# A change to a kernel

A Trainium2 kernel in raw Bass. Each change is traced through the code before it is run; then its result is given, and at the end why.

## The inputs

The reference program's inputs, by name, type and shape:

~~~text
x: float32 [16, 128, 1024]
ctx_4096: float32 [16, 128, 1024]
g_xattn: float32 [2]
g_ffn: float32 [2]
L0_xattn_Wq: float32 [128, 128]
L0_xattn_bq: float32 [128]
L0_xattn_Wk: float32 [128, 128]
L0_xattn_bk: float32 [128]
L0_xattn_Wv: float32 [128, 128]
L0_xattn_bv: float32 [128]
L0_xattn_Wo: float32 [128, 128]
L0_xattn_bo: float32 [128]
L0_ffn_gamma: float32 [1024]
L0_ffn_beta: float32 [1024]
L0_ffn_w1: float32 [1024, 1024]
L0_ffn_b1: float32 [1024]
L0_ffn_w3: float32 [1024, 1024]
L0_ffn_b3: float32 [1024]
L1_xattn_Wq: float32 [1024, 1024]
L1_xattn_bq: float32 [1024]
L1_xattn_Wk: float32 [1024, 1024]
L1_xattn_bk: float32 [1024]
L1_xattn_Wv: float32 [1024, 1024]
L1_xattn_bv: float32 [1024]
L1_xattn_interference: float32 [16, 4, 4]
L1_xattn_amp: float32 [1]
L1_xattn_Wo: float32 [1024, 1024]
L1_xattn_bo: float32 [1024]
L1_ffn_gate_w: float32 [2752, 1024]
L1_ffn_up_w: float32 [2752, 1024]
L1_ffn_down_w: float32 [1024, 2752]
L1_ffn_gate_a: float32 [16, 1024]
L1_ffn_gate_b: float32 [2752, 16]
L1_ffn_up_a: float32 [16, 1024]
L1_ffn_up_b: float32 [2752, 16]
L1_ffn_down_a: float32 [16, 2752]
L1_ffn_down_b: float32 [1024, 16]
~~~

## The kernel

This version passes the check below. Parts that the changes do not touch are left out, as marked.

~~~python
from contextlib import ExitStack
import concourse.bass as bass
from concourse import mybir
F32 = mybir.dt.float32
F32R = mybir.dt.float32r
BF16 = mybir.dt.bfloat16
I32 = mybir.dt.int32
ALU = mybir.AluOpType
ACT = mybir.ActivationFunctionType
AX = mybir.AxisListType
P = 128
B = 16
D = 1024
NK = D // P
# ... lines 15 to 19 left out
    def sb(self, name, shape, dt=F32):
        return self.ctx.enter_context(self.nc.sbuf_tensor(f"{self.tag}_{name}", shape, dt))
    def ps(self, name, shape, dt=F32):
        return self.ctx.enter_context(self.nc.psum_tensor(f"{self.tag}_{name}", shape, dt))
    def sem(self, name):
        return self.nc.alloc_semaphore(name=f"{self.tag}_{name}")
# ... lines 26 to 29 left out
def wait_apart(eng, settled, *waits):
    waits = [(sem, value if isinstance(value, int) else eng.to_reg(value)) for sem, value in waits]
    eng.wait_ge(settled, 1)
    for sem, value in waits:
        eng.wait_ge(sem, value)
def window_attention(nc, x_in, ctx_in, gates, wq, wk, wv, wo, bq, bk, bv, bo, x_out):
    H, W = 8, 16
    HD = P // H
    G, NG = 32, P // 32
# ... lines 39 to 43 left out
    XS = 5
# ... lines 45 to 47 left out
        cond = s.sb("cond", [P, 2, D])
# ... lines 49 to 51 left out
        vt = s.sb("vt", [P, NK, P])
# ... lines 53 to 56 left out
        on = s.sb("on", [P, D])
# ... lines 58 to 60 left out
        bias = s.sb("bias", [P, 4])
# ... lines 62 to 64 left out
        ident = s.sb("ident", [P, P])
# ... lines 66 to 75 left out
        mx = s.sb("mx", [P, NK * H])
# ... lines 77 to 85 left out
        S = {n: s.sem(n) for n in names}
        xl = [s.sem(f"xl{i}") for i in range(XS)]
# ... lines 88 to 106 left out
            def store(b):
                sp.wait_ge(S["res"], b + 1)
                sp.dma_start(x_out[b], y[:, :]).then_inc(S["out"], 16)
            def store_values(n):
                sp.wait_ge(S["sbv"], 2 * n + 2)
                if n >= 2:
                    sp.wait_ge(vld[n % 2], 16 * H * (n // 2))
                sp.dma_start(vs[n % 2, PAD:PAD + D, :].rearrange("(k p) c -> p k c", p=P), vt[:, :, :]).then_inc(S["vst"], 16)
# ... lines 115 to 288 left out
                dve.tensor_reduce(mx[:, :], scu, AX.X, ALU.max).then_inc(S["mx"], 1)
            def shift(n):
                dve.wait_ge(S["mx"], n + 1)
                dve.tensor_tensor(scu, scu, mx[:, :].unsqueeze(2).to_broadcast([P, NK * H, W]), ALU.subtract).then_inc(S["sub"], 1)
# ... lines 293 to 303 left out
            def result(b):
                dve.wait_ge(S["wo"], b + 1)
                past(dve, "out", 16 * b)
                dve.scalar_tensor_tensor(out=y[:, :], in0=pvp[:, :], scalar=bias[:, 3:4],
                                         in1=x[:, b % XS, :], op0=ALU.add, op1=ALU.add).then_inc(S["res"], 1)
# ... lines 309 to 420 left out
def layer_norm_steps(nc, dve, S, n, src, st, mv, rstd_ready, tag=""):
# ... lines 422 to 428 left out
def quantized_ffn_queries(nc, x_in, gates, gamma, beta, w1, b1, w3, b3, x_out, wq_in, bq, mixing, amp, q_out):
    QMAX = 127.0
    MAGIC = 1.5 * 2 ** 23
    M = mixing.shape[2]
    NW = 2 * NK
    with ExitStack() as ctx:
# ... lines 435 to 437 left out
        rows = s.sb("rows", [P, 4, D])
        qwh = s.sb("qwh", [P, NK, NK, P], F32R)
        qwl = s.sb("qwl", [P, NK, NK, P], F32R)
        xt = [s.sb(f"xt{i}", [P, 2, NK, 2 * P], F32R) for i in range(2)]
# ... lines 442 to 453 left out
        ident = s.sb("ident", [P, P])
        identb = s.sb("identb", [P, P], BF16)
        ones = s.sb("ones", [P, P])
        diag = s.sb("diag", [P, 2, P])
        gm = s.sb("gm", [P, P // M, M])
        mt = s.sb("mt", [P, NK, M])
        am = s.sb("am", [P, 2])
        braw = s.sb("braw", [P, NK])
        bmix = s.sb("bmix", [P, NK])
# ... lines 463 to 473 left out
        raw = [xn, h, u, r, v]
        NR = len(raw)
        mix = y[:, :].rearrange("p (k g m) -> p k g m", k=NK, m=M)
# ... lines 477 to 481 left out
        gps = s.ps("gps", [P, 2, 512])
# ... lines 483 to 487 left out
        S = {n: s.sem(n) for n in names}
        qo = [s.sem(f"qo{i}") for i in range(2)]
        wld = [s.sem(f"wld{i}") for i in range(NR)]
        qld = [s.sem(f"qld{i}") for i in range(4)]
# ... lines 492 to 508 left out
            def store(b):
                sp.wait_ge(S["res"], b + 1)
                sp.dma_start(x_out[b], y[:, :]).then_inc(S["out"], 16)
            def store_queries(c, m):
                sp.wait_ge(S["ge"], NK * c + 2 * m + 2)
                sp.dma_start(q_out.rearrange("b p n t -> p b n t")[:, 2 * c:2 * c + 2, 2 * m:2 * m + 2, :],
                             yq[m % 2][:, :, :, :]).then_inc(qo[m % 2], 16)
# ... lines 516 to 571 left out
            pool.tensor_copy(identb[:, :], ident[:, :]).then_inc(S["c1"], 1)
# ... lines 573 to 592 left out
            def weights(n):
                i, ob = n // NK, n % NK
                act.wait_ge(S["wt"], n + 1)
                act.copy(wt[:, i, :, P * ob:P * ob + P], tb[:, :, :]).then_inc(S["wte"], 1)
                act.wait_ge(S["dg"], n + 1)
                if i:
                    act.activation(swb[:, 1, P * ob:P * ob + P], sbc[:, n % 2, :], ACT.Copy, scale=g[:, 1:2]).then_inc(S["swb"], 1)
                else:
                    act.copy(swb[:, 0, P * ob:P * ob + P], sbc[:, n % 2, :]).then_inc(S["swb"], 1)
# ... lines 602 to 707 left out
                dve.tensor_tensor(qwl[:, n, :, :], wps[:, :, :], qwh[:, n, :, :], ALU.subtract).then_inc(S["ql"], 1)
            def mixer():
                dve.wait_ge(S["mixl"], 48)
                dve.tensor_scalar(am[:, 1:2], am[:, 0:1], 0.1, None, ALU.mult).then_inc(S["am"], 1)
                dve.wait_ge(S["am"], 1)
                dve.tensor_scalar(mt[:, :, :], mt[:, :, :], am[:, 1:2], None, ALU.mult).then_inc(S["mt"], 1)
# ... lines 714 to 718 left out
                dve.tensor_tensor(mixf, mixf, ident[:, :].unsqueeze(1).to_broadcast([P, NK, P]), ALU.add).then_inc(S["mix"], 1)
# ... lines 720 to 739 left out
                dve.tensor_tensor(x[:, n % 4, :], x[:, n % 4, :], rows[:, 3, :], ALU.add).then_inc(S["xb"], 1)
# ... lines 741 to 769 left out
            def result(n):
                dve.wait_ge(S["mm2"], n + 1)
                dve.wait_ge(S["out"], 16 * n)
                dve.scalar_tensor_tensor(out=y[:, :], in0=ps2[:, :], scalar=sv[:, 0:1], in1=swb[:, 1, :],
                                         op0=ALU.mult, op1=ALU.mult).then_inc(S["t2"], 1)
                dve.wait_ge(S["t2"], n + 1)
                dve.wait_ge(S["xb"], n + 1)
                dve.tensor_tensor(y[:, :], y[:, :], x[:, n % 4, :], ALU.add).then_inc(S["res"], 1)
# ... lines 778 to 852 left out
        def _(pe):
# ... lines 854 to 858 left out
            def weights(n):
                pe.wait_ge(S["wq"], n + 1)
                pe.wait_ge(S["wte"], n)
                turn(xq).then_inc(S["wt"], 1)
                pe.wait_ge(S["dge"], n + 1)
                pe.wait_ge(S["swb"], n)
                pe.matmul(sbc[:, n % 2, :], ones[:, :], diag[:, n % 2, :], start=True, stop=True).then_inc(S["dg"], 1)
# ... lines 866 to 947 left out
                queries(B // 2 - 2, n)
            for a in range(2):
                turn_y(B - 1, a)
# ... lines 951 to 957 stand in the diff
    def flat(rows):
        return rows.rearrange("r n -> (r n)").rearrange("(p c) -> p c", p=P)
    NB = w.shape[0] // P
    M = mixing.shape[2]
    NC = TOK // 512
    with ExitStack() as ctx:
        s = Scope(nc, ctx, tag)
        xh = s.sb("xh", [P, NK, TOK], F32R)
        xl = s.sb("xl", [P, NK, TOK], F32R)
        wraw = early["wraw"]
# ... lines 968 to 974 stand in the diff
        ident = s.sb("ident", [P, P])
        am = s.sb("am", [P, 2])
        braw = s.sb("braw", [P, NB])
# ... lines 978 to 983 stand in the diff
        bps = gps[:, 0, 0:NB]
# ... lines 985 to 994 stand in the diff
            sp.dma_start(am[:, 0:1], everywhere(amp, P)).then_inc(S["consts"], 16)
            sp.dma_start(braw[:, :], bias).then_inc(S["consts"], 16)
            def load_x(n):
                if n >= 2:
                    sp.wait_ge(S["xt"], n - 1)
                sp.dma_start(x[:, n % 2, :], x_in[n]).then_inc(xld[n % 2], 16)
            def load_w(n, i):
                sp.dma_start(wraw[i][:, :], w.rearrange("(o p) n -> o p n", p=P)[n]).then_inc(S["wld"], 16)
            load_x(0)
            load_x(1)
            load_w(0, 0)
            for n in range(2, 8):
                load_x(n)
            sp.wait_ge(S["wld"], 16)
# ... lines 1009 to 1036 stand in the diff
            pool.memset(ident[:, :], 0.0).then_inc(S["c1"], 1)
            pool.wait_ge(S["c1"], 1)
            pool.affine_select(out=ident[:, :], in_=ident[:, :], compare_op=ALU.not_equal, fill=1.0, base=0,
                               pattern=[[-1, P]], channel_multiplier=1)
            pool.affine_select(out=gm[:, :, :], in_=gm[:, :, :], compare_op=ALU.is_ge, fill=0.0, base=0,
                               pattern=[[-M, P // M], [0, M]], channel_multiplier=1).then_inc(S["c1"], 1)
# ... lines 1043 to 1048 stand in the diff
                act.dma_start(factors[:, at:at + width], flat(a)).then_inc(S["factors"], 16)
            def high(c):
                for n in range(4 * c, 4 * c + 4):
                    act.wait_ge(S["xt"], n + 1)
                    act.copy(xh[:, :, P * n:P * n + P], turned(n).rearrange("p (k t) -> p k t", t=P)).then_inc(S["xth"], 1)
            def weights(n, i):
                act.wait_ge(S["wp"], n + 1)
# ... lines 1056 to 1069 stand in the diff
            act.copy(bmix[:, :], bps).then_inc(S["bm"], 1)
            act.wait_ge(S["bm"], 1)
            for c in range(NC):
                if c + 1 < NC:
                    high(c + 1)
                if c == 2:
# ... lines 1076 to 1093 stand in the diff
            dve.wait_ge(S["c1"], 3)
            dve.tensor_scalar(am[:, 1:2], am[:, 0:1], 0.1, None, ALU.mult).then_inc(S["am"], 1)
            dve.wait_ge(S["am"], 1)
            dve.tensor_scalar(mt[:, :, :], mt[:, :, :], am[:, 1:2], None, ALU.mult).then_inc(S["mt"], 1)
            dve.wait_ge(S["mt"], 1)
            for k in range(NK):
                dve.tensor_tensor(mix[:, k, :, :], gm[:, :, :], mt[:, k, :].unsqueeze(1).to_broadcast([P, P // M, M]),
                                  ALU.mult).then_inc(S["mg"], 1)
            dve.wait_ge(S["mg"], NK)
            dve.tensor_tensor(mix[:, :, :, :].rearrange("p k g m -> p k (g m)"), mix[:, :, :, :].rearrange("p k g m -> p k (g m)"),
                              ident[:, :].unsqueeze(1).to_broadcast([P, NK, P]), ALU.add).then_inc(S["mix"], 1)
            def rest(c):
                for n in range(4 * c, 4 * c + 4):
                    dve.wait_ge(S["xth"], n + 1)
                    dve.tensor_tensor(xl[:, :, P * n:P * n + P], turned(n).rearrange("p (k t) -> p k t", t=P),
                                      xh[:, :, P * n:P * n + P], ALU.subtract).then_inc(S["xtl"], 1)
# ... lines 1110 to 1125 stand in the diff
            def turn(n):
                pe.wait_ge(xld[n % 2], 16 * (n // 2) + 16)
                if n >= 2:
                    pe.wait_ge(S["xtl"], n - 1 if n < 13 else n)
                for k in range(NK):
                    m = pe.transpose(turned(n)[:, P * k:P * k + P], x[:, n % 2, P * k:P * k + P], ident[:, :])
                m.then_inc(S["xt"], 1)
            def weights(n, i):
                pe.wait_ge(S["wld"], 16 * n + 16)
                pe.wait_ge(S["wl"], n)
                for k in range(NK):
# ... lines 1137 to 1143 stand in the diff
                    if first:
                        pe.wait_ge(S["xtl"], 4 * c + 4)
                        if c == 0:
# ... lines 1147 to 1152 stand in the diff
                        if first and c < NC - 1 and k % 2 == 0:
                            turn(4 * c + 4 + k // 2)
                        for a, (l, r) in enumerate(((wh, xh), (wh, xl), (wl, xh))):
                            m = pe.matmul(gps[:, c, :], l[i][:, k, :], r[:, k, 512 * c:512 * c + 512],
                                          start=(k == 0 and a == 0), stop=(k == NK - 1 and a == 2))
                    m.then_inc(S["g"], 1)
# ... lines 1159 to 1161 left out
            pe.wait_ge(S["mix"], 1)
            weights(0, 0)
            turn(3)
            for n in range(NB):
# ... lines 1166 to 1188 stand in the diff
    VW = 32
    SCALE = HD ** -0.5
    TURN, ATTEND, BACK = 2, 3, 4
    EVENTS = list("SSSSSSOSWSV")
    RING = len(EVENTS)
    WO_AT = {2: 4, 3: 5, 6: 6, 7: 7}
    with ExitStack() as ctx:
# ... lines 1196 to 1206 stand in the diff
        on = [s.sb(f"on{i}", [P, D]) for i in range(2)]
        oh = s.sb("oh", [P, NK, P], F32R)
        ol = s.sb("ol", [P, NK, P], F32R)
        x, xb, y, yn = early["wo"]
        st = s.sb("st", [P, 2, 6])
        mv = s.sb("mv", [P, 2])
        half = s.sb("half", [P, 1])
        rstd = s.sb("rstd", [P, 1])
# ... lines 1215 to 1221 stand in the diff
        tps = s.ps("tps", [P, U, P])
# ... lines 1223 to 1231 stand in the diff
                c, out = 0, []
                for ev in EVENTS:
                    if not (first and ev in "OW") and not (last and ev == "V"):
# ... lines 1235 to 1237 left out
            before = [("V", 0, 1)] if first else [(ev, c, 1) for ev, c, _ in events(False, False)]
            own = events(first, last)
            every = before + own
            for k, (ev, c, _) in enumerate(own):
                at = k + len(before) - 2
# ... lines 1243 to 1256 left out
        LAST = RING - 1
        def batches(eng, body):
# ... lines 1259 to 1261 left out
            with eng.Fori(1, (B - 2) // 2) as j:
                body(2 * j + 1, 1, False, False)
                body(2 * j + 2, 0, False, False)
            body(B - 1, 1, False, True)
        def lagging(b, c, lag):
# ... lines 1267 to 1283 stand in the diff
            sp.wait_ge(S["wowl"], 5)
            sp.dma_start(x[:, :], x_in[0]).then_inc(S["xl"], 16)
# ... lines 1286 to 1344 stand in the diff
                pool.wait_ge(S["aggr"], 2 * n + 2)
                pool.tensor_tensor(rstd[:, :], mv[:, 1:2], half[:, :], ALU.pow).then_inc(S["rstd"], 1)
            def residual(n):
                pool.wait_ge(S["xl"], 16 * n + 16)
                pool.wait_ge(S["gbo"], 1)
                if isinstance(n, int) and n == 0:
                    pool.wait_ge(S["wowl"], NK)
                pool.wait_ge(S["res"], n)
                pool.tensor_tensor(xb[:, :], x[:, :], gbo[:, :], ALU.add).then_inc(S["xb"], 1)
            batches(pool, body)
# ... lines 1355 to 1358 left out
        def _(act):
# ... lines 1360 to 1377 left out
            def body(b, par, first, last):
                for ev, c, k, holder in schedule(first, last):
# ... lines 1380 to 1393 left out
                    if ev == "O":
                        act.wait_ge(S["ov"], b)
                        act.copy(oh[:, :, :], ring[:, slot_of(par == 0, k), :, :]).then_inc(S["oh"], 1)
            batches(act, body)
# ... lines 1398 to 1401 left out
                evac_pv(n - NK + k - ATTEND, k - ATTEND)
            act.wait_ge(S["ov"], B)
            act.copy(oh[:, :, :], ring[:, LAST % 2, :, :]).then_inc(S["oh"], 1)
# ... lines 1405 to 1411 stand in the diff
                                         in1=woh[:, k, :], op0=ALU.mult, op1=ALU.subtract).then_inc(S["wowl"], 1)
            for k in range(4):
                wo_low(k)
            dve.wait_ge(S["ones"], 4)
            def values(par, sl, n):
                dve.wait_ge(S["vt"], n + 1)
                if not isinstance(n, int) or n >= 2:
                    dve.wait_ge(S["pv"], NK * (n - 1))
# ... lines 1420 to 1437 left out
                dve.tensor_tensor(ol[:, :, :], ring[:, sl, :, :], oh[:, :, :], ALU.subtract).then_inc(S["ol"], 1)
            def result(n, sl):
                dve.wait_ge(S["w"], n + 1)
                dve.wait_ge(S["xb"], n + 1)
                dve.wait_ge(S["out"], 16 * n)
                dve.tensor_tensor(y[:, :], rflat[:, sl, :], xb[:, :], ALU.add).then_inc(S["res"], 1)
# ... lines 1444 to 1447 left out
            def body(b, par, first, last):
                for ev, c, k, holder in schedule(first, last):
                    sl = slot_of(par == 0, k)
# ... lines 1451 to 1453 left out
                        dve.tensor_reduce(mx[:, c % 2, :], ring[:, sl, :, :], AX.X, ALU.max).then_inc(S["mx"], 1)
# ... lines 1455 to 1480 left out
            result(B - 1, (LAST + 1) % 2)
            dve.wait_ge(S["res"], B)
            norm_rows(B - 1)
        @block.tensor
# ... lines 1485 to 1502 stand in the diff
                pe.wait_ge(S["te"], i)
                for u in range(U):
                    m = pe.transpose(tps[:, u, :], e[:, c % 4, u, :], ident[:, :])
                m.then_inc(S["t"], 1)
            def attend(i, par, c, b):
                if c == 0:
                    pe.wait_ge(S["vaf"], b + 1)
                pe.wait_ge(S["te"], i + 1)
                pe.wait_ge(S["pve"], i)
# ... lines 1512 to 1536 left out
            def body(b, par, first, last):
                for ev, c, k, holder in schedule(first, last):
                    sl = slot_of(par == 0, k)
# ... lines 1540 to 1569 left out
def swiglu_ffn(nc, x_in, norm_in, gates, gate_wt, up_wt, down_wt, gate_a, up_a, gate_b, up_b, down_a, down_b, out):
    HID = gate_wt.shape[1]
    NF = -(-HID // P)
    LAST = NF - 1
    REST = HID - LAST * P
    NC = TOK // 512
# ... lines 1576 to 1582 left out
    with ExitStack() as ctx:
        s = Scope(nc, ctx, "g")
        base = -(-nc.sbuf_base // 32) * 32
        ctx.enter_context(nc.sbuf_tensor("g_arena", [P, LAST * SLOT + D], F32R))
        def at(name, slot, shape):
# ... lines 1588 to 1592 left out
        sl = [at(f"sl{i}", 21 + i * 0.1875, [P, 3, P]) for i in range(2)]
# ... lines 1594 to 1597 left out
        raw = [s.sb(f"raw{m}", [P, D]) for m in range(3)]
        act_out = s.sb("act_out", [P, 2, 512])
        xb = [s.sb(f"xb{i}", [P, D]) for i in range(2)]
        h = s.sb("h", [P, RING, 2, 256], F32R)
        ident = s.sb("ident", [P, P])
        g = s.sb("g", [P, 2])
        sg, hf = act_out[:, 0, :], act_out[:, 1, :]
        res = [xb[0][:, :], xb[1][:, :], raw[0][:, :], act_out[:, :, :].rearrange("p a n -> p (a n)")]
        ps = s.ps("ps", [P, 8, 512])
        gps = ps[:, 0:4, :].rearrange("p (b m) n -> p b m n", m=2)
# ... lines 1608 to 1610 left out
        BANK = (4, 6, 0, 2)
# ... lines 1612 to 1615 left out
        S = {n: s.sem(n) for n in names}
        xld = [s.sem(f"xld{i}") for i in range(10)]
        wld = [s.sem(f"wld{m}") for m in range(3)]
# ... lines 1619 to 1628 left out
        def parts(f, m):
# ... lines 1630 to 1811 left out
                pool.tensor_tensor(wt[m][i][:, 1, :], raw[m][:, :], wt[m][i][:, 0, :], ALU.subtract).then_inc(S["wl"], 1)
            low(0, 0, 0)
            low(0, 0, 1)
            def step(f, i):
                if is_last(f):
                    return
                low(f + 1, 1 - i, 0)
                if isinstance(f, int) and f == NF - 4:
                    pool.wait_ge(S["wp"], merged(f + 1, 0) + 1)
                    pool.memset(sl[1][0:UP, 0, REST:P].bitcast(F32), 0.0).then_inc(S["zl"], 1)
                if not is_last(f + 1):
                    low(f + 1, 1 - i, 1)
# ... lines 1824 to 1877 left out
            def step(f, i):
                for c in range(NC):
                    if isinstance(f, int) and f == 0 and c < NC - 1:
                        for n in range(TC * c + TC + 1, min(TC * c + 2 * TC + 1, NT)):
                            high_x(n)
                    gated(f, i, c)
                    if c < 2 and not is_last(f) and not (c and is_last(f + 1)):
                        high(f + 1, 1 - i, c)
                    if is_last(f):
                        for k in range(2 * c, 2 * c + 2):
                            high_down(k)
# ... lines 1889 to 1892 left out
        def _(dve):
# ... lines 1894 to 1913 left out
            def gated(f, i, c):
# ... lines 1915 to 1919 left out
                else:
                    src, rows = gps[:, c % 2, 1, :], slice(0, P)
# ... lines 1922 to 1924 left out
                to = h[rows, 2 * (c % 2):2 * (c % 2) + 2, :, :]
# ... lines 1926 to 1936 left out
            def step(f, i):
                for c in range(NC):
                    if isinstance(f, int) and f == 0 and c < NC - 1:
                        for n in range(TC * c + TC + 1, min(TC * c + 2 * TC + 1, NT)):
                            low_x(n)
                    gated(f, i, c)
                    if c < 3 and not is_last(f) and not (c == 1 and is_last(f + 1)):
                        merge(f + 1, c)
                    if is_last(f):
                        for k in range(2 * c, 2 * c + 2):
                            low_down(k)
# ... lines 1948 to 1950 left out
            def result(q, t):
                n = TC * q + t
                dve.wait_ge(S["pd"], NP * q + NP - 1 + t // 2)
                dve.wait_ge(rld[t], 16 * q + 16)
                dve.tensor_tensor(res[t], ps[:, BANK[t]:BANK[t] + 2, :].rearrange("p a n -> p (a n)"), res[t],
                                  ALU.add).then_inc(S["res"], 1)
# ... lines 1957 to 1960 left out
        def _(pe):
            pe.wait_ge(S["c1"], 2)
            def turn(n):
                src, done, value = place(n)
# ... lines 1965 to 2007 left out
            def step(f, i):
                first = isinstance(f, int) and f == 0
                for c in range(NC):
                    n = NC * f + c
                    if first:
                        pe.wait_ge(S["xtl"], TC * c + TC)
                    if c == 0:
                        pe.wait_ge(S["wl"], parts(f, 0) + 1 if first or is_last(f) else parts(f, 1) + 1)
                    if not (first and c < 2):
                        pe.wait_ge(S["hf"], n - 1)
                    w = product(f, i, c, 0)
                    if first and c == 0:
                        pe.wait_ge(S["wl"], parts(f, 1) + 1)
                    if not is_last(f):
                        w = product(f, i, c, 1)
                    w.then_inc(S["gu"], 1)
                    if c < 3 and not is_last(f) and not (c == 1 and (is_last(f + 1) or together(f + 1))):
                        merge(f + 1, 1 - i, c)
            blocks(pe, step)
            def down_piece(q, p, tile):
# ... lines 2028 to 2031 left out
                for t in (0, 1) if p % 2 == 0 else (2, 3):
# ... lines 2033 to 2041 left out
                    cols = slice(P * (t % 2), P * (t % 2) + P)
                    for o in range(2):
                        os = slice(512 * o, 512 * o + 512)
                        to = ps[:, BANK[t] + o, :]
# ... lines 2046 to 2058 left out
def gated_decoder(nc, a, out):
    def scratch(name, shape):
        return nc.dram_tensor(name, shape, F32, kind="Internal").ap()
    x1, x2, x3 = (scratch(f"x{i}", (B, P, D)) for i in (1, 2, 3))
    x3n = scratch("x3n", (B, P, D))
    x, cond = a["x"], a["ctx_4096"]
    w = {n: a[f"L0_xattn_{n}"] for n in ("Wq", "Wk", "Wv", "Wo", "bq", "bk", "bv", "bo")}
    window_attention(nc, x, cond, a["g_xattn"], w["Wq"], w["Wk"], w["Wv"], w["Wo"],
# ... lines 2067 to 2073 stand in the diff
    rank, hid = a["L1_ffn_down_a"].shape
    names = ("gate_a", "up_a", "down_a", "gate_b", "up_b", "down_b")
    factors = [a["L1_ffn_" + n] for n in names]
# ... lines 2077 to 2085 stand in the diff
def kernel(**inputs):
    import numpy as _np
    import concourse.bacc as _bacc
    from concourse import mybir as _mybir
    from concourse.bass_utils import run_bass_kernel_spmd as _run
    v = {name: _np.asarray(value) for name, value in inputs.items()}
    for name in ["L0_xattn_W" + n for n in "qkvo"] + ["L1_xattn_Wo"] + ["L1_ffn_" + n for n in
# ... lines 2093 to 2100 left out
    mixing = v["L1_xattn_interference"].reshape(heads // per, per, 1, lanes, lanes).transpose(1, 2, 3, 0, 4)
# ... lines 2102 to 2113 left out
~~~

## The check

Each version is built for the chip and then run in the instruction-level simulator with its race detector on. The run must end, and the outputs must be finite and agree with the reference within bounds. A version can fail by a data race, a semaphore race, a deadlock, NaN or inf, wrong values, a read of memory that it has not written, or a refusal by the build. The simulator fills memory that was never written with NaN and refuses most reads of bytes that still belong to an earlier tile.

## Change 1, to the kernel above

~~~diff
--- before.py
+++ after.py
@@ -951,7 +951,8 @@
             for n in range(NK):
                 queries(B // 2 - 1, n)
 TOK = B * P
-def projections(nc, tag, x_in, w, bias, mixing, amp, out, left, right, out_left, out_right, early, E, gates, wot, q_in):
+COPIES = ((0, 0, 1), (0, 1, 0))
+def projections(nc, tag, x_in, w, bias, mixing, amp, q_in, qk, values, left, right, out_left, out_right, early, E, gates, wot):
     jobs = [(a, o, (0, 1, 0)) for a, o in zip(left, out_left)] + [(a, o, (0, 0, 1)) for a, o in zip(right, out_right)]
     widths = [a.shape[0] * a.shape[1] // P for a, _, _ in jobs]
     starts = [sum(widths[:n]) for n in range(len(jobs))]
@@ -968,7 +969,7 @@
         wh = [s.sb(f"wh{i}", [P, NK, P], F32R) for i in range(2)]
         wl = [s.sb(f"wl{i}", [P, NK, P], F32R) for i in range(2)]
         x = early["x"]
-        y = s.sb("y", [P, 2, TOK])
+        y = s.sb("y", [P, 4, TOK // 2])
         mt = s.sb("mt", [P, NK, M])
         mix = s.sb("mix", [P, NK, P // M, M])
         gm = s.sb("gm", [P, P // M, M])
@@ -978,6 +979,7 @@
         bmix = s.sb("bmix", [P, NB])
         factors = early["factors"][:, 0:sum(widths)]
         parts = s.sb("parts", [P, 2, sum(widths)], F32R)
+        qs = parts[:, :, 0:D]
         wps = s.ps("wps", [P, NK, P])
         gps = s.ps("gps", [P, NC, 512])
         tps2 = s.ps("tps", [P, D])
@@ -985,10 +987,24 @@
         def turned(n):
             return tps2[:, :] if n % 2 or n >= 12 else gps[:, 2:4, :].rearrange("p c n -> p (c n)")
         xld = [s.sem(f"xld{i}") for i in range(2)]
-        names = ("consts c1 am mt mg mix xt xth xtl wld wp wh wl bp bm g ge out "
-                 "factors high low stacks").split()
+        names = ("consts c1 am mt mg mix xt xth xtl wld wp wh wl bp bm g ge gl out "
+                 "factors high low stacks qld qh ql qst").split()
         S = {n: s.sem(n) for n in names}
+        kst = [s.sem(f"kst{i}") for i in range(2)]
+        KST = 16 * 2 * len(COPIES[1])
+        QST = 16 * 2 * len(COPIES[0])
         block = ctx.enter_context(nc.Block())
+        def middle_blocks(eng, step):
+            with eng.Fori(0, NK // 2 - 1) as j:
+                for i in range(2):
+                    step(2 * j + 1 + i, 1 - i, True, ((2 * j + i, i),))
+            step(NK - 1, 1, True, ((NK - 2, 0), (NK - 1, 1)))
+            step(NK, 0, False, ((NK, 0), (NK + 1, 1)))
+            with eng.Fori(NK // 2, NB // 2 - 2) as j:
+                for i in range(2):
+                    step(2 * j + 1 + i, 1 - i, False, ((2 * j + 2 + i, i),))
+            step(NB - 3, 1, False, ((NB - 2, 0),))
+            step(NB - 2, 0, False, ((NB - 1, 1),))
         @block.sync
         def _(sp):
             sp.dma_start(mt[:, :, :], mixing).then_inc(S["consts"], 16)
@@ -1009,28 +1025,65 @@
             load_w(1, 1)
             for n in range(8, B):
                 load_x(n)
-            def store(n, i):
-                wait_apart(sp, S["c1"], (S["ge"], NC * n + NC), (S["out"], 16 * n))
-                sp.dma_start(out.rearrange("b p n t -> n p b t")[n],
-                             y[:, i, :].rearrange("p (b t) -> p b t", t=P)).then_inc(S["out"], 16)
-            with sp.Fori(0, NB // 2 - 1) as j:
-                for i in range(2):
-                    wait_apart(sp, S["c1"], (S["wld"], 32 * j + 16 * i + 32), (S["wp"], 2 * j + i + 1))
-                    load_w(2 * j + 2 + i, i)
-                    store(2 * j + i, i)
+            def store_keys(n, h):
+                wait_apart(sp, S["c1"], (S["gl"], NC * n + 2 * h + 2))
+                for j, part in enumerate(COPIES[1]):
+                    for a in range(2):
+                        to = qk[B // 2 * h:B // 2 * h + B // 2].rearrange("b n w a j r t -> n w a j r b t")
+                        sp.dma_start(to[n, 1, a, j], y[64 * a:64 * a + 64, 2 * h + part, :].rearrange("p (b t) -> p b t", t=P)
+                                     ).then_inc(kst[h], 16)
+            def store_values(n, i):
+                if isinstance(n, int):
+                    sp.wait_ge(S["ge"], NC * n + NC)
+                    if n > NK:
+                        sp.wait_ge(S["out"], 16 * (n - NK))
+                else:
+                    wait_apart(sp, S["c1"], (S["ge"], NC * n + NC), (S["out"], 16 * (n - NK)))
+                sp.dma_start(values.rearrange("b p n t -> n p b t")[n - NK],
+                             y[:, 2 * i:2 * i + 2, :].rearrange("p h (b t) -> p (h b) t", t=P)).then_inc(S["out"], 16)
+            def load_queries(b, i):
+                sp.dma_start(x[:, i, :], q_in[b]).then_inc(S["qld"], 16)
+            def store_queries(b, i):
+                wait_apart(sp, S["c1"], (S["ql"], b + 1))
+                for j, part in enumerate(COPIES[0]):
+                    for a in range(2):
+                        to = qk.rearrange("b n w a j r t -> b w a j r n t")
+                        sp.dma_start(to[b, 0, a, j], qs[64 * a:64 * a + 64, part, :].bitcast(F32).rearrange("p (n t) -> p n t", t=P)
+                                     ).then_inc(S["qst"], 16)
+            def step(n, i, key, batches):
+                if not isinstance(n, int) or n + 2 < NB:
+                    wait_apart(sp, S["c1"], (S["wld"], 16 * n + 32), (S["wp"], n + 1))
+                    load_w(n + 2, i)
+                for b, at in batches[0:1]:
+                    load_queries(b, at)
+                if key:
+                    store_keys(n, 0)
+                for b, at in batches[0:1]:
+                    store_queries(b, at)
+                for b, at in batches[1:]:
+                    load_queries(b, at)
+                if key:
+                    store_keys(n, 1)
+                for b, at in batches[1:]:
+                    store_queries(b, at)
+                if not key:
+                    store_values(n, i)
+            step(0, 0, True, ())
             sp.wait_ge(S["xt"], B)
+            middle_blocks(sp, step)
             sp.wait_ge(S["wp"], NB)
-            sp.wait_ge(S["low"], 1)
+            sp.wait_ge(S["ql"], B)
             sp.dma_start(early["g"][:, 0:1], everywhere(gates[1:2], P)).then_inc(E["g"], 16)
-            sp.dma_start(early["q"], q_in[0]).then_inc(E["ql"], 16)
-            sp.wait_ge(S["out"], 16 * NK)
-            sp.dma_start(early["kv"][:, 0:NK, :], out[0][:, 0:NK, :]).then_inc(E["k0"], 16)
+            for h in range(2):
+                sp.wait_ge(kst[h], KST * NK)
+            sp.wait_ge(S["qst"], QST * B)
+            stacked_loads(sp, early["qk"], qk, 0, 0, E["qk0"])
             for k in range(4):
                 sp.dma_start(early["wo"][k][:, :], wot.rearrange("(k p) n -> k p n", p=P)[k]).then_inc(E[f"wo{k}"], 16)
-            store(NB - 2, 0)
-            store(NB - 1, 1)
-            sp.wait_ge(S["out"], 16 * NB)
-            sp.dma_start(early["kv"][:, NK:2 * NK, :], out[0][:, NK:2 * NK, :]).then_inc(E["kvl"], 16)
+            store_values(NB - 1, 1)
+            sp.wait_ge(S["out"], 16 * NK)
+            sp.wait_ge(S["stacks"], 16 * 3 * len(jobs))
+            sp.dma_start(early["v"], values[0]).then_inc(E["vl"], 16)
         @block.gpsimd
         def _(pool):
             pool.memset(gm[:, :, :], 1.0)
@@ -1043,6 +1096,11 @@
             pool.wait_ge(S["c1"], 2)
             pool.affine_select(out=gm[:, :, :], in_=gm[:, :, :], compare_op=ALU.is_ge, fill=0.0, base=M - 1,
                                pattern=[[M, P // M], [0, M]], channel_multiplier=-1).then_inc(S["c1"], 1)
+            def step(n, i, key, batches):
+                for b, at in batches:
+                    pool.wait_ge(S["qh"], b + 1)
+                    pool.tensor_tensor(qs[:, 1, :], x[:, at, :], qs[:, 0, :], ALU.subtract).then_inc(S["ql"], 1)
+            middle_blocks(pool, step)
         @block.scalar
         def _(act):
             for (a, _, _), at, width in zip(jobs, starts, widths):
@@ -1056,14 +1114,33 @@
                 if not isinstance(n, int) or n >= 2:
                     act.wait_ge(S["g"], NC * (n - 1))
                 act.copy(wh[i][:, :, :], wps[:, :, :]).then_inc(S["wh"], 1)
-            def result(n, i, c):
-                slot_free = [(S["out"], 16 * (n - 1))] if c == 0 and not (isinstance(n, int) and n < 2) else []
+            def key_result(n, c):
+                slot_free = [(kst[c // 2], KST * n)] if c % 2 == 0 and not (isinstance(n, int) and n == 0) else []
                 wait_apart(act, S["c1"], (S["g"], NC * n + c + 1), *slot_free)
-                act.activation(y[:, i, bass.ts(c, 512)], gps[:, c, :], ACT.Identity,
+                act.activation(y[:, c // 2 * 2, bass.ts(c % 2, 512)].bitcast(F32R), gps[:, c, :], ACT.Identity,
                                bias=bmix[:, bass.ts(n, 1)]).then_inc(S["ge"], 1)
-            def results(n, i):
+            def value_result(n, i, c):
+                slot_free = []
+                if c == 0:
+                    slot_free = [(kst[i], KST * NK) if isinstance(n, int) and n < NK + 2 else (S["out"], 16 * (n - NK - 1))]
+                wait_apart(act, S["c1"], (S["g"], NC * n + c + 1), *slot_free)
+                act.activation(y[:, 2 * i + c // 2, bass.ts(c % 2, 512)], gps[:, c, :], ACT.Identity,
+                               bias=bmix[:, bass.ts(n, 1)]).then_inc(S["ge"], 1)
+            def query_high(b, at):
+                act.wait_ge(S["qld"], 16 * b + 16)
+                if not (isinstance(b, int) and b == 0):
+                    act.wait_ge(S["qst"], QST * b)
+                act.copy(qs[:, 0, :], x[:, at, :]).then_inc(S["qh"], 1)
+            def step(n, i, key, batches):
+                if not isinstance(n, int) or n + 1 < NB:
+                    weights(n + 1, 1 - i)
                 for c in range(NC):
-                    result(n, i, c)
+                    if key:
+                        key_result(n, c)
+                    else:
+                        value_result(n, i, c)
+                    if c % 2 and c // 2 < len(batches):
+                        query_high(*batches[c // 2])
             high(0)
             weights(0, 0)
             act.wait_ge(S["bp"], 1)
@@ -1076,18 +1153,15 @@
                     weights(1, 1)
                     act.wait_ge(S["factors"], 16 * len(jobs))
                     act.copy(parts[:, 0, :], factors[:, :]).then_inc(S["high"], 1)
-                result(0, 0, c)
+                key_result(0, c)
             act.wait_ge(S["low"], 1)
             for (a, o, which), at, width in zip(jobs, starts, widths):
                 R = a.shape[0]
                 for i, part in enumerate(which):
                     act.dma_start(flat(o[R * i:R * i + R, :]), parts[:, part, at:at + width].bitcast(F32)).then_inc(S["stacks"], 16)
-            with act.Fori(0, NB // 2 - 1) as j:
-                for i in range(2):
-                    weights(2 * j + 2 + i, i)
-                    results(2 * j + 1 + i, 1 - i)
-            results(NB - 1, 1)
             act.wait_ge(S["stacks"], 16 * 3 * len(jobs))
+            middle_blocks(act, step)
+            step(NB - 1, 1, False, ())
         @block.vector
         def _(dve):
             dve.wait_ge(S["consts"], 48)
@@ -1110,16 +1184,27 @@
             def weights(n, i):
                 dve.wait_ge(S["wh"], n + 1)
                 dve.tensor_tensor(wl[i][:, :, :], wps[:, :, :], wh[i][:, :, :], ALU.subtract).then_inc(S["wl"], 1)
+            def key_rest(n, c):
+                wait_apart(dve, S["c1"], (S["ge"], NC * n + c + 1))
+                cols = bass.ts(c % 2, 512)
+                dve.scalar_tensor_tensor(out=y[:, c // 2 * 2 + 1, cols].bitcast(F32R), in0=gps[:, c, :], scalar=bmix[:, bass.ts(n, 1)],
+                                         in1=y[:, c // 2 * 2, cols], op0=ALU.add, op1=ALU.subtract).then_inc(S["gl"], 1)
+            def step(n, i, key, batches):
+                weights(n + 1, 1 - i)
+                for c in range(NC):
+                    if key:
+                        key_rest(n, c)
             rest(0)
             weights(0, 0)
             for c in range(1, NC):
                 rest(c)
-            weights(1, 1)
+                if c == NC - 1:
+                    weights(1, 1)
+                key_rest(0, c - 1)
+            key_rest(0, NC - 1)
             dve.wait_ge(S["high"], 1)
             dve.tensor_tensor(parts[:, 1, :], factors[:, :], parts[:, 0, :], ALU.subtract).then_inc(S["low"], 1)
-            with dve.Fori(1, NB // 2) as j:
-                for i in range(2):
-                    weights(2 * j + i, i)
+            middle_blocks(dve, step)
         @block.tensor
         def _(pe):
             pe.wait_ge(S["c1"], 3)
@@ -1137,7 +1222,7 @@
                     m = pe.matmul(wps[:, k, :], wraw[i][:, P * k:P * k + P],
                                   mix[:, n % NK, :, :].rearrange("p g m -> p (g m)"), start=True, stop=True)
                 m.then_inc(S["wp"], 1)
-            def products(n, i):
+            def products(n, i, key):
                 first = isinstance(n, int) and n == 0
                 pe.wait_ge(S["wl"], n + 1)
                 for c in range(NC):
@@ -1147,6 +1232,8 @@
                             pe.wait_ge(S["bm"], 1)
                         if c == 2:
                             weights(1, 1)
+                    elif key or isinstance(n, int) and n == NK:
+                        pe.wait_ge(S["gl"], NC * n + c - (NC - 1))
                     else:
                         pe.wait_ge(S["ge"], NC * n + c - (NC - 1))
                     for k in range(NK):
@@ -1166,23 +1253,27 @@
                 m = pe.matmul(bps[:, n:n + 1], mix[:, n % NK, :, :].rearrange("p g m -> p (g m)"), braw[:, n:n + 1],
                               start=True, stop=True)
             m.then_inc(S["bp"], 1)
-            products(0, 0)
-            with pe.Fori(0, NB // 2 - 1) as j:
-                for i in range(2):
-                    weights(2 * j + 2 + i, i)
-                    products(2 * j + 1 + i, 1 - i)
-            products(NB - 1, 1)
+            def step(n, i, key, batches):
+                weights(n + 1, 1 - i)
+                products(n, i, key)
+            products(0, 0, True)
+            middle_blocks(pe, step)
+            products(NB - 1, 1, False)
+def stacked_loads(sp, tile, qk, b, r, done):
+    for a in range(2):
+        src = qk.rearrange("b (r n) w a j (d m) t -> b r a (j d) (n w) (m t)", n=2, m=4)
+        sp.dma_start(tile[64 * a:64 * a + 48].rearrange("p n w t -> p (n w) t").bitcast(F32), src[b, r, a]).then_inc(done, 16)
 def lane_tiles(nc, ctx, columns):
     s = Scope(nc, ctx, "early")
     rows = s.sb("x", [P, 2, D])
     raw = [s.sb(f"wraw{i}", [P, D]) for i in range(2)]
     factors = s.sb("factors", [P, max(columns, D)])
-    tiles = {"x": rows, "wraw": raw, "factors": factors, "kv": s.sb("kv", [P, 2 * NK, P]), "g": s.sb("g", [P, 2]),
-             "q": factors[:, 0:D].rearrange("p (k t) -> p k t", t=P),
+    tiles = {"x": rows, "wraw": raw, "factors": factors, "qk": s.sb("qk", [P, 2, 2, 4 * P], F32R), "g": s.sb("g", [P, 2]),
+             "v": factors[:, 0:D].rearrange("p (k t) -> p k t", t=P),
              "wo": [rows[:, 0, :], rows[:, 1, :], raw[0], raw[1]]}
-    sems = {n: s.sem(n) for n in "g ql k0 kvl wo0 wo1 wo2 wo3".split()}
+    sems = {n: s.sem(n) for n in "g qk0 vl wo0 wo1 wo2 wo3".split()}
     return tiles, sems
-def lane_attention(nc, early, E, q_in, kv_in, x_in, wot, bo, x_out, norm_out):
+def lane_attention(nc, early, E, qk_in, v_in, x_in, wot, bo, x_out, norm_out):
     U = 8
     HD = P // U
     M = 4
@@ -1196,11 +1287,9 @@
         s = Scope(nc, ctx, "a")
         woh = s.sb("woh", [P, NK, D], F32R)
         wol = s.sb("wol", [P, NK, D], F32R)
-        q = [early["q"], s.sb("q1", [P, NK, P])]
-        kv = [early["kv"], s.sb("kv1", [P, 2 * NK, P])]
+        qk = [early["qk"]] + [s.sb(f"qk{r}", [P, 2, 2, M * P], F32R) for r in range(1, 4)]
+        v = [early["v"], s.sb("v1", [P, NK, P])]
         va = [s.sb(f"va{i}", [P, NK * U, VW]) for i in range(2)]
-        km = s.sb("km", [P, 2, M, P])
-        um = s.sb("um", [P, M])
         e = s.sb("e", [P, 4, U, P])
         pt = s.sb("pt", [P, 2, U, P])
         ou = [s.sb(f"ou{i}", [P, 2, P]) for i in range(2)]
@@ -1215,7 +1304,6 @@
         gbo = s.sb("gbo", [P, D])
         g = early["g"]
         ident = s.sb("ident", [P, P])
-        um1 = s.sb("um1", [P, 2, 16, M])
         mx = s.sb("mx", [P, 2, U])
         rs = s.sb("rs", [P, 2, U])
         ring = s.ps("ring", [P, 2, U, P])
@@ -1223,9 +1311,10 @@
         vps = s.ps("vps", [P, 512])
         ops = s.ps("ops", [P, 512])
         rflat = ring[:, :, :, :].rearrange("p s u t -> p s (u t)")
-        names = ("consts c1 um gate gbo wow wowl ones km s vt ov w mx sub ex t te pv pve ot rcp on oh ol vaf xl xb res "
+        names = ("consts c1 gate gbo wow wowl ones s vt ov w mx sub ex t te pv pve ot rcp on oh ol vaf xl xb res "
                  "out stats aggr rstd yn ynout").split()
-        S = {n: s.sem(n) for n in names} | {"ql": E["ql"], "kvl": E["kvl"]}
+        S = {n: s.sem(n) for n in names} | {"vl": E["vl"]}
+        qkl = [E["qk0"]] + [s.sem(f"qkl{r}") for r in range(1, 4)]
         block = ctx.enter_context(nc.Block())
         def schedule(first, last):
             def events(first, last):
@@ -1267,17 +1356,20 @@
             return (8 * b + c - lag, b, c - lag) if c >= lag else (8 * b + c - lag, b - 1, c - lag + NK)
         @block.sync
         def _(sp):
-            def load(b, par):
-                sp.dma_start(kv[par][:, :, :], kv_in[b]).then_inc(S["kvl"], 16)
-                sp.dma_start(q[par][:, :, :], q_in[b]).then_inc(S["ql"], 16)
+            def load_values(b, par):
+                sp.dma_start(v[par][:, :, :], v_in[b]).then_inc(S["vl"], 16)
+            def load_stacked(b, r):
+                sp.wait_ge(S["s"], NK * b - NK + 2 * r + 2)
+                stacked_loads(sp, qk[r], qk_in, b, r, qkl[r])
             def load_wo(k):
                 sp.wait_ge(S["wowl"], k - 3)
                 sp.dma_start(early["wo"][k % 4][:, :], wot.rearrange("(k p) n -> k p n", p=P)[k]).then_inc(E[f"wo{k % 4}"], 16)
+            for r in range(1, 4):
+                stacked_loads(sp, qk[r], qk_in, 0, r, qkl[r])
             load_wo(4)
             load_wo(5)
-            sp.wait_ge(S["kvl"], 16)
-            sp.wait_ge(S["ql"], 16)
-            load(1, 1)
+            sp.wait_ge(S["vl"], 16)
+            load_values(1, 1)
             load_wo(6)
             load_wo(7)
             sp.dma_start(gbo[:, :], everywhere(bo, P)).then_inc(S["consts"], 16)
@@ -1286,59 +1378,56 @@
             def store_norm(n):
                 sp.wait_ge(S["yn"], n + 1)
                 sp.dma_start(norm_out[n], yn[:, :]).then_inc(S["ynout"], 16)
+            def load_rows(n):
+                sp.wait_ge(S["xb"], n)
+                sp.dma_start(x[:, :], x_in[n]).then_inc(S["xl"], 16)
+            def store_rows(n):
+                sp.wait_ge(S["res"], n + 1)
+                sp.dma_start(x_out[n], y[:, :]).then_inc(S["out"], 16)
             def batch(b, par):
-                sp.wait_ge(S["kvl"], 16 * b + 32)
-                sp.wait_ge(S["ql"], 16 * b + 32)
-                sp.wait_ge(S["t"], NK * b + NK)
-                load(b + 2, par)
-                sp.wait_ge(S["xb"], b + 1)
-                sp.dma_start(x[:, :], x_in[b + 1]).then_inc(S["xl"], 16)
-                if not isinstance(b, int) or b:
-                    store_norm(b - 1)
-                sp.wait_ge(S["res"], b + 1)
-                sp.dma_start(x_out[b], y[:, :]).then_inc(S["out"], 16)
+                on = not isinstance(b, int)
+                if on or b + 1 < B:
+                    load_stacked(b + 1, 0)
+                if on or b + 2 < B:
+                    sp.wait_ge(S["vl"], 16 * b + 32)
+                    sp.wait_ge(S["vt"], b + 1)
+                    load_values(b + 2, par)
+                if on or b >= 1:
+                    load_rows(b)
+                for r in range(1, 3):
+                    if on or b + 1 < B:
+                        load_stacked(b + 1, r)
+                if on or b >= 2:
+                    store_norm(b - 2)
+                if on or b + 1 < B:
+                    load_stacked(b + 1, 3)
+                if on or b >= 1:
+                    store_rows(b - 1)
             batch(0, 0)
             batch(1, 1)
             with sp.Fori(1, (B - 2) // 2) as j:
                 for par in range(2):
                     batch(2 * j + par, par)
             for b in (B - 2, B - 1):
-                if b == B - 2:
-                    sp.wait_ge(S["xb"], b + 1)
-                    sp.dma_start(x[:, :], x_in[b + 1]).then_inc(S["xl"], 16)
-                store_norm(b - 1)
-                sp.wait_ge(S["res"], b + 1)
-                sp.dma_start(x_out[b], y[:, :]).then_inc(S["out"], 16)
+                batch(b, b % 2)
+            store_norm(B - 2)
+            store_rows(B - 1)
             store_norm(B - 1)
             sp.wait_ge(S["out"], 16 * B)
             sp.wait_ge(S["ynout"], 16 * B)
         @block.gpsimd
         def _(pool):
             pool.memset(half[:, :], -0.5)
-            pool.memset(um1[:, :, :, :], 1.0)
             pool.memset(ident[:, :], 0.0).then_inc(S["c1"], 1)
             pool.wait_ge(S["c1"], 1)
             pool.affine_select(out=ident[:, :], in_=ident[:, :], compare_op=ALU.not_equal, fill=1.0, base=0,
-                               pattern=[[-1, P]], channel_multiplier=1)
-            pool.affine_select(out=um1[:, :, :, :], in_=um1[:, :, :, :], compare_op=ALU.is_equal, fill=0.0, base=0,
-                               pattern=[[-64, 2], [-M, 16], [-1, M]], channel_multiplier=1).then_inc(S["c1"], 1)
+                               pattern=[[-1, P]], channel_multiplier=1).then_inc(S["c1"], 1)
             for i in range(2):
                 pool.memset(va[i][:, :, HD + 1:VW], 0.0).then_inc(S["ones"], 1)
                 pool.memset(va[i][:, :, HD:HD + 1], 1.0).then_inc(S["ones"], 1)
-            pool.wait_ge(S["um"], 1)
             def body(b, par, first, last):
-                if first:
-                    pool.wait_ge(E["k0"], 16)
-                else:
-                    pool.wait_ge(S["kvl"], 16 * b + 16)
-                for c in range(NK):
-                    i = NK * b + c
-                    if not (first and c < 2):
-                        pool.wait_ge(S["s"], i - 1)
-                    pool.tensor_tensor(km[:, c % 2, :, :], um[:, :].unsqueeze(2).to_broadcast([P, M, P]),
-                                       kv[par][:, c, :].unsqueeze(1).to_broadcast([P, M, P]), ALU.mult).then_inc(S["km"], 1)
-                    if c == 1 and not first:
-                        residual(b - 1)
+                if not first:
+                    residual(b - 1)
                 if not isinstance(b, int) or b >= 2:
                     power(b - 2)
             def power(n):
@@ -1405,7 +1494,6 @@
         @block.vector
         def _(dve):
             dve.wait_ge(S["c1"], 2)
-            dve.tensor_reduce(um[:, :], um1[:, :, :, :].rearrange("p a d m -> p m (a d)"), AX.X, ALU.add).then_inc(S["um"], 1)
             def wo_low(k):
                 dve.wait_ge(S["wow"], k + 1)
                 dve.scalar_tensor_tensor(out=wol[:, k, :], in0=early["wo"][k % 4][:, :], scalar=g[:, 1:2],
@@ -1485,18 +1573,19 @@
         def _(pe):
             pe.wait_ge(S["c1"], 2)
             def values(par, sl, b):
-                pe.wait_ge(S["kvl"], 16 * b + 16)
+                pe.wait_ge(S["vl"], 16 * b + 16)
                 for c in range(NK):
-                    m = pe.transpose(ring[:, sl, c, :], kv[par][:, NK + c, :], ident[:, :])
+                    m = pe.transpose(ring[:, sl, c, :], v[par][:, c, :], ident[:, :])
                 m.then_inc(S["vt"], 1)
             def scores(b, par, c, sl):
-                pe.wait_ge(S["km"], NK * b + c + 1)
-                if c == 0:
-                    pe.wait_ge(S["ql"], 16 * b + 16)
-                for a in range(2):
-                    rows = slice(64 * a, 64 * a + 64)
-                    m = pe.matmul(rflat[:, sl, 512 * a:512 * a + 512], q[par][rows, c, :],
-                                  km[rows, c % 2, :, :].rearrange("p m t -> p (m t)"), start=True, stop=True)
+                if c % 2 == 0:
+                    pe.wait_ge(qkl[c // 2], 32 * b + 32)
+                tile = qk[c // 2]
+                for h in range(M):
+                    for a in range(2):
+                        rows = slice(64 * a, 64 * a + 3 * HD)
+                        m = pe.matmul(ring[:, sl, M * a + h, :], tile[rows, c % 2, 0, P * h:P * h + P],
+                                      tile[rows, c % 2, 1, P * h:P * h + P], start=True, stop=True)
                 m.then_inc(S["s"], 1)
             def turn(i, c):
                 pe.wait_ge(S["ex"], i + 1)
@@ -2067,7 +2156,8 @@
                      w["bq"], w["bk"], w["bv"], w["bo"], x1)
     f = {n: a[f"L0_ffn_{n}"] for n in ("gamma", "beta", "w1", "b1", "w3", "b3")}
     q = scratch("q", (B, P, NK, P))
-    kv = scratch("kv", (B, P, 2 * NK, P))
+    qk = scratch("qk", (B, NK, 2, 2, 3, 64, P))
+    v = scratch("v", (B, P, NK, P))
     mixing, amp = a["L1_xattn_interference"], a["L1_xattn_amp"]
     quantized_ffn_queries(nc, x1, a["g_ffn"], f["gamma"], f["beta"], f["w1"], f["b1"], f["w3"], f["b3"], x2,
                           a["L1_xattn_Wq"], a["L1_xattn_bq"], mixing, amp, q)
@@ -2077,9 +2167,9 @@
     stacks = [scratch(n + "_stack", (3 * rank, f.shape[1])) for n, f in zip(names, factors)]
     with ExitStack() as ctx:
         tiles, sems = lane_tiles(nc, ctx, sum(f.shape[0] * f.shape[1] // P for f in factors))
-        projections(nc, "kv", cond, a["L1_xattn_Wkv"], a["L1_xattn_bkv"], mixing, amp, kv,
-                    factors[:3], factors[3:], stacks[:3], stacks[3:], tiles, sems, a["g_xattn"], a["L1_xattn_Wo"], q)
-        lane_attention(nc, tiles, sems, q, kv, x2, a["L1_xattn_Wo"], a["L1_xattn_bo"], x3, x3n)
+        projections(nc, "kv", cond, a["L1_xattn_Wkv"], a["L1_xattn_bkv"], mixing, amp, q, qk, v,
+                    factors[:3], factors[3:], stacks[:3], stacks[3:], tiles, sems, a["g_xattn"], a["L1_xattn_Wo"])
+        lane_attention(nc, tiles, sems, qk, v, x2, a["L1_xattn_Wo"], a["L1_xattn_bo"], x3, x3n)
     gate_a, up_a, down_a, gate_b, up_b, down_b = stacks
     swiglu_ffn(nc, x3, x3n, a["g_ffn"], a["L1_ffn_gate_w"], a["L1_ffn_up_w"], a["L1_ffn_down_w"],
                gate_a, up_a, gate_b, up_b, down_a, down_b, out)
~~~

### Trace

1. Inventory, in diff order.
   - `projections` gets `qk, values` in place of `out`; `COPIES` is added.
   - `y` goes from `[P,2,TOK]` to `[P,4,1024]`, same bytes. `qs` aliases `parts[:, :, 0:D]`.
   - New semaphores in `projections` are gl, qld, qh, ql, qst and kst[0..1]. `middle_blocks` drives all engines.
   - SP gets key, value and query stores plus query loads into `x`. Pool gets the query low part.
   - ACT gets `key_result`, `value_result`, `query_high`. DVE gets `key_rest`. PE waits on gl for keys.
   - `lane_tiles` holds `qk` and `v` (on factors). `lane_attention` drops km, um, um1, q, kv and loads stacked tiles.
   - SP batch order and scores (K=48) change. DRAM `kv` becomes `qk` and `v`.

2. Loop cover, with NB=16 and NK=8.
   - Fori(0,3) gives n=1..6 with query batches 0..5. Then n=7 takes 6,7 and n=8 takes 8,9.
   - Fori(4,6) gives n=9..12 with batches 10..13. n=13 takes 14 and n=14 takes 15.
   - PE, ACT and DVE make weights 2..15 here; products(15) and results(15) follow. SP loads w up to 15 (`n + 2 < NB`). Nothing is missed or doubled.

3. Prologue: can `key_rest(0, c - 1)` inside DVE's rest loop stall PE?
   - key_rest(0,0) needs ge 1, so g 1. PE's c=0 contains turn(4..7), and turn(7) waits xtl 6, supplied by rest(1), which precedes key_rest(0,0).
   - PE's c=1 has turn(10) waiting xtl 9, from rest(2), issued after key_rest(0,0), whose g 1 is already given.
   - PE's c=2 has turn(13) waiting xtl 13, from rest(3), after key_rest(0,1), which needs g 2 only. weights(1,1) on DVE needs ACT's weights(1,1) at c=2. No cycle.
   - `low` comes after key_rest(0,3), which needs ge 4; ACT gives it before waiting low.

4. PSUM reuse.
   - products(n), chunk c, waits gl ≥ 4(n-1)+c+1 for n=1..8. DVE reads bank c after ge, so both readers are done.
   - For n=9..15 ge has the same index; only ACT reads value banks.

5. Query pipeline.
   - `load_queries(b)` always follows `store_queries(b-1)`, which waits ql ≥ b, so both readers of older `x` slots are done and qld has one DMA in flight.
   - The first load comes after `sp.wait_ge(S["xt"], B)`.
   - `query_high` waits qst 96·b (six DMAs of 16). Pool follows qh. `parts` is reused only after ACT's stacks wait. The chain closes.

6. Shapes of the query load: `x[:, i, :]` is [128,1024], while `q_in[b]` is [128,8,128]. Element counts and order agree, as both rows are 1024 contiguous elements. Whether the builder insists on equal rank is not decided by the printed lines, so this remains a build risk only. The other new DMAs match: store_keys [64,8,128], store_queries [64,8,128], store_values [128,16,128], stacked loads [48,4,512].

7. Key slots of `y`. Half h uses y[2h] and y[2h+1].
   - key_result(n,0) waits kst[0] ≥ 96n and key_result(n,2) waits kst[1] ≥ 96n. n=1 needs 96, n=7 needs 672. DVE's low half follows ge.
   - store_keys(7,1) then starts six DMAs that read y[:,2] and y[:,3]. They take kst[1] to 768.

8. Value slots. Who waits for kst[1] ≥ 768 before y[:,2] is rewritten? The line is `slot_free = [(kst[i], KST * NK) if isinstance(n, int) and n < NK + 2 else (S["out"], 16 * (n - NK - 1))]`.
   - n=8 comes from `step(NK, 0, ...)`, an int, i=0: it waits kst[0] ≥ 768, which covers y[0] and y[1].
   - n=9 comes from `eng.Fori(NK // 2, NB // 2 - 2)`: j=4, i=0, `step(2 * j + 1 + i, 1 - i, ...)`. n is a register expression, so `isinstance(n, int)` is false. It waits out ≥ 16·(9-9)=0, which is always met.
   - value_result(9,1,0) then writes y[:,2,0:512]. The n=9 slot has no kst[1] wait.
   - n=10 waits out 16 and n=11 waits out 32, both right. Only n=9 lacks its guard.

9. Does another chain cover it?
   - ACT's last kst[1] wait is 672. SP waits for kst[1] only after `middle_blocks`. PE's products(9) wait on ge and wl; neither reaches the DMA's completion.
   - `query_high(8)` waits qst ≥ 768, so store_queries(7), issued after store_keys(7,1) on the same queue, has completed. The Trainium skill's DMA page says completion is not FIFO per issuing engine, and names the DMA's own completion semaphore as the ordering. It does say that within one queue of one SDMA engine a later completion implies earlier reads finished. With 64-partition copies at k=16 this could shelter real reads, but it is no semaphore edge between these DMAs and the ACT write.
   - A detector that orders by each DMA's own semaphore sees a read of y[:,2] and a write of it unordered. This suspicion stands.

10. Attention scores.
    - a=0 writes ring sub-slots 0..3 and a=1 writes 4..7, each group one 2 KiB bank, so the two row tiles use different banks.
    - Each matmul is a closed single-matmul group, and `start=True` does not disturb the finished neighbour's data.
    - Rows 64a..64a+47 are exactly those loaded. The contraction sums high·high, high·low, low·high from COPIES (0,0,1) and (0,1,0). Channel 4d+m maps to head m, as the removed mask had it.

11. Attention loads.
    - load_stacked(b+1,r) waits s ≥ 8b+2r+2, after both chunks of r. PE waits qkl 32b+32, two DMAs per batch.
    - `v` reloads after vt ≥ b+1 and vl. `early["v"]` lands after ql B (through qh and low, so factors are read) and after stacks.
    - load_rows(b) waits xb b. store_rows(b-1) waits res b, and DVE's result(b) needs out 16b, issued in SP's batch b. residual(b-1) needs xl 16b, issued in batch b-1. No cycle shows.

12. Weighing. The arithmetic, banks and other waits hold. The one missing guard is the first trip of the value Fori, where n=9 reuses y[:,2:4] with a zero wait instead of kst[1] ≥ 768. The likely first failure is a data race between ACT's write and the key store's read of `y`. Doubt remains over whether the same-queue qst wait counts as order, and a lesser one over the ranks in `load_queries`.

Verdict before the run: it fails with a data race (chance of passing: 32 in 100).

### Result

The version passed the check. It also gave the right result on a Trainium2 chip.

## Why change 1 passed

A near version deadlocked:

~~~text
DeadlockException: Deadlock detected!
simulate(): machine quiescent with 40 timeline(s) still parked — deadlock:
  core 0 I-10707: parked on SemWait { wait: SyncWait { sync_type: semaphore, id: 115, ant_name: Some("kv_xt"), wait_mode: sem_ge_imm, wait_value: Some(14), wait_reg: None }, receive_overhead_ns: 0 }
  core 0 I-11260: parked on SemWait { wait: SyncWait { sync_type: semaphore, id: 133, ant_name: Some("kv_qh"), wait_mode: sem_ge_reg, wait_value: None, wait_reg: Some("Pool_tmp_11257") }, receive_overhead_ns: 35 }
[cut]
~~~

From that version to this one:

~~~diff
--- before.py
+++ after.py
@@ -1199,5 +1199,5 @@
             for c in range(1, NC):
                 rest(c)
-                if c == 2:
+                if c == NC - 1:
                     weights(1, 1)
                 key_rest(0, c - 1)
~~~

The riskiest place is the DVE prologue, where `weights(1, 1)` must come after `rest(3)`. The guard `if c == NC - 1:` puts it there.

DVE's `weights(1, 1)` waits for wh 2. ACT increments it in its own `weights(1, 1)` at c = 2, which follows `high(3)`. `high(3)` needs xt 13 to 16. PE's `turn(13)` makes xt 14 and first waits xtl 13, the increment of the first trip of `rest(3)`.

In the near version, `if c == 2:` put DVE's wait for wh 2 before `rest(3)`. The cycle was DVE on wh 2, ACT on xt 14, PE on xtl 13, DVE. The message shows the wait `kv_xt` 14 without naming the engine. It fits ACT's `high(3)` at n = 13 and equally SP's `load_x(15)`, which waits for xt 14 too; both hang on the same `turn(13)`. The register wait on `kv_qh` is Pool's wait for query work that ACT never reached, a consequence. The other parked waits are cut, so the PE and DVE ends are read from the code.

Here `rest(3)` gives xtl 13 to 16 before DVE waits for wh 2. The interleaved `key_rest(0, c - 1)` calls need only ge 1 and 2 before `rest(2)` and `rest(3)`, and ACT gives those without xtl 13. The deciding rule comes from the code: each engine runs its waits in program order, so the increment that closes the chain must precede the wait that depends on it.

The trace in hindsight. The last two points of step 9, carried into step 12, led to the wrong forecast. The recount in step 8 is right: at n = 9 the term `(S["out"], 16 * (n - NK - 1))` is 0 and names no kst[1]. Step 9 found the shelter and then discounted it by assuming a detector rule that nothing printed supports.

Before value_result(9) ACT runs query_high(8), which waits qst 768. That includes store_queries(7), issued by SP after store_keys(7, 1). Both move 64 partitions, so by the Trainium skill's DMA page k is 16 and they use the same engines. On one engine's queue, a later completion guarantees that earlier descriptors finished reading. The key store only reads `y`, so that suffices for this overwrite. Why the checker accepted it is not shown; likely it credits that order.

Step 3 reached the right place but closed it with "needs ACT's weights(1,1) at c=2. No cycle", without following `high(3)` to `turn(13)` and `rest(3)`. Its conclusion holds only because of `if c == NC - 1:`. Step 6's rank doubt did not stop the build.

To carry over. When a wait is moved within an interleaved prologue, follow its producer back through everything that engine runs first, and check that no step needs an increment placed after the moved wait. For an SBUF slot that a store only reads, check whether a later DMA on the same engines and queue, already waited for, covers that read before calling a race.
